# A change to a kernel

A Trainium2 kernel in raw Bass. Each change is traced through the code before it is run; then its result is given, and at the end why.

## The inputs

From the reference program:

~~~python
kernel_name = 'mk_decoder_preln_d4_seqx_r8_a0a6e4'
~~~

The reference program's inputs, by name, type and shape:

~~~text
x: float32 [16, 128, 128]
ctx_1024: float32 [16, 128, 128]
fside_SxS2_0: float32 [128, 128]
L0_attn_W_attn: float32 [128, 384]
L0_attn_W_proj: float32 [128, 128]
L0_xattn_ifgate_w: float32 [16, 384]
L0_xattn_ifgate_b: float32 [16]
L0_xattn_outnorm_w: float32 [128]
L0_ffn_w_gate: float32 [128, 8]
L0_ffn_w_noise: float32 [128, 8]
L0_ffn_Wd: float32 [8, 128, 64]
L0_ffn_bd: float32 [8, 64]
L0_ffn_Wu: float32 [8, 64, 128]
L0_ffn_bu: float32 [8, 128]
L1_attn_rotation_params: float32 [16, 8]
L1_attn_entangle_params: float32 [16, 8]
L1_xattn_ln_g: float32 [128]
L1_xattn_ln_b: float32 [128]
L1_xattn_cln_g: float32 [128]
L1_xattn_cln_b: float32 [128]
L1_xattn_Wq: float32 [128, 1024]
L1_xattn_Wkv: float32 [128, 128]
L1_xattn_Wo: float32 [1024, 128]
L1_xattn_Wff1: float32 [128, 1024]
L1_xattn_Wff2: float32 [512, 128]
L1_ffn_W1: float32 [512, 128]
L1_ffn_b1: float32 [512]
L1_ffn_W2: float32 [128, 512]
L1_ffn_b2: float32 [128]
L1_ffn_scale: float32 []
L2_attn_W_in: float32 [128, 512]
L2_attn_conv_w: float32 [256, 1, 4]
L2_attn_conv_b: float32 [256]
L2_attn_W_x: float32 [256, 96]
L2_attn_W_dt: float32 [64, 256]
L2_attn_b_dt: float32 [256]
L2_attn_A_log: float32 [256, 16]
L2_attn_D_param: float32 [256]
L2_attn_W_out: float32 [256, 128]
L2_xattn_W_q: float32 [128, 1024]
L2_xattn_W_k: float32 [128, 1024]
L2_xattn_W_v: float32 [128, 1024]
L2_xattn_W_out: float32 [1024, 128]
L2_xattn_b_out: float32 [128]
L2_ffn_w_gate: float32 [352, 128]
L2_ffn_w_up: float32 [352, 128]
L2_ffn_w_down: float32 [128, 352]
L3_attn_Wq: float32 [128, 512]
L3_attn_bq: float32 [512]
L3_attn_Wk: float32 [128, 512]
L3_attn_bk: float32 [512]
L3_attn_Wv: float32 [128, 512]
L3_attn_bv: float32 [512]
L3_attn_Wo: float32 [512, 128]
L3_attn_bo: float32 [128]
L3_attn_alpha: float32 [8, 64]
L3_attn_aug_param: float32 [1, 8, 64]
L3_attn_ln_scale: float32 [128]
L3_attn_ln_bias: float32 [128]
L3_xattn_w: float32 [1, 1, 128]
L3_xattn_u: float32 [1, 1, 128]
L3_ffn_gate_w: float32 [14, 128]
L3_ffn_w1: float32 [14, 128, 256]
L3_ffn_b1: float32 [14, 256]
L3_ffn_w2: float32 [14, 256, 128]
L3_ffn_b2: float32 [14, 128]
~~~

## The kernel

This version passes the check below. Parts that the changes do not touch are left out, as marked.

~~~python
from contextlib import ExitStack
import numpy as np
import concourse.bass as bass
from concourse import mybir
from concourse.alu_op_type import AluOpType as ALU
F32 = mybir.dt.float32
BF16 = mybir.dt.bfloat16
U32 = mybir.dt.uint32
I32 = mybir.dt.int32
ACT = mybir.ActivationFunctionType
AX = mybir.AxisListType
P = 128
NB = 16
D = 128
QUAD = 4
NQ = NB // QUAD
TOK = NB * P
QT = QUAD * P
# ... lines 19 to 46 left out
def whole(x):
    return isinstance(x, int)
def after(eng, sem, value):
    if whole(value) and value <= 0:
        return
    eng.wait_ge(sem, value)
def heads4(ap):
    return ap.rearrange("p (h k) -> p h k", h=4)
# ... lines 55 to 63 left out
class Scope:
    def __init__(self, nc, G, tag):
        self.nc, self.G, self.tag, self.stack, self.sems = nc, G, tag, ExitStack(), []
# ... lines 67 to 72 left out
    def sb(self, name, shape, dt=F32):
        return self.stack.enter_context(self.nc.sbuf_tensor(f"{self.tag}_{name}", shape, dt))
    def sem(self, name):
        handle = self.nc.alloc_semaphore(f"{self.tag}_{name}")
        self.sems.append(handle)
        return handle
# ... lines 79 to 88 left out
class Link:
    def __init__(self, eng, sem, base=0):
        self.eng, self.sem, self.base, self.n = eng, sem, base, 0
    def __call__(self, ins):
        self.n += 1
        ins.then_inc(self.sem, 1)
        self.eng.wait_ge(self.sem, self.base + self.n)
    def note(self, ins):
        self.n += 1
        ins.then_inc(self.sem, 1)
    def catch(self):
        self.eng.wait_ge(self.sem, self.base + self.n)
def row_stats(nc, s, src, eps):
# ... lines 102 to 108 left out
    own, ready, rstd, exponent = s.sem("stats_own"), s.sem("var_ready"), s.sem("rstd"), s.sem("exponent")
# ... lines 110 to 115 left out
        both, apart, spread, apart2 = (small[:, n, bs] for n in range(4))
# ... lines 117 to 131 left out
def layernorm(nc, G, tag, weights, src=None, outT=None, eps=1e-5, gT=None, bT=None, also=None, fetch=None, more=()):
    src = src or (lambda b: G.x[:, b, :])
    outT = G.xnT if outT is None else outT
    first, G.started = not G.started, True
    spent, G.spent = G.spent, []
    for handle in G.cleared:
        nc.release_semaphore(handle)
    G.cleared = []
    with Scope(nc, G, f"ln_{tag}") as s:
        mean, rs, rstd, stats_of, rstd_of = row_stats(nc, s, src, eps)
        normed, turned, stored = (s.sem(n) for n in ("normed", "turned", "stored"))
        block = s.block()
        @block.sync
        def _(sp):
            if fetch:
                for group in EARLY:
                    sp.wait_ge(G.loaded[group], 16)
                sp.dma_start(G.pack[fetch], G.aps[fetch]).then_inc(G.loaded[fetch], 16)
            clear_spent(nc, G, sp, spent)
            for group in (weights, *more) if weights else ():
                sp.wait_ge(G.loaded[group], 16)
        @block.vector
        def _(dve):
            for half in range(2):
                if first:
                    dve.wait_ge(G.loaded[f"x{half}"], 16)
                stats_of(dve, half)
            for b in range(NB):
                if b % (NB // 2) == 0:
                    dve.wait_ge(rstd, 1 + b // (NB // 2))
                view, dst = src(b), G.xn[:, b, :]
                if len(view.shape) == 3:
                    dst = dst.rearrange("p (h d) -> p h d", h=view.shape[1])
                nc.vector.tensor_scalar(dst, view, mean[:, b:b + 1], rs[:, b:b + 1], ALU.subtract, ALU.mult)\
                  .then_inc(normed, 1)
            if first:
                small_constants(nc, G, dve)
            if also:
                dve.wait_ge(G.loaded[weights], 16)
                also(dve)
        @block.gpsimd
        def _(pool):
            for half in range(2):
                rstd_of(pool, half)
        @block.tensor
        def _(pe):
            if first:
                pe.wait_ge(G.loaded["const"], 16)
            for q in range(NQ):
                pe.wait_ge(normed, QUAD * (q + 1))
                for j in range(QUAD):
                    mm = nc.tensor.transpose(G.ps[:, q, j * P:(j + 1) * P], G.xn[:, q * QUAD + j, :], G.c["ident"])
                mm.then_inc(turned, 1)
        @block.scalar
        def _(act):
            for q in range(NQ):
                act.wait_ge(turned, q + 1)
                dst, bank = outT[:, q * QUAD:(q + 1) * QUAD, :], heads4(G.ps[:, q, :])
                if gT is None:
                    nc.scalar.copy(dst, bank).then_inc(stored, 1)
                else:
                    nc.scalar.activation(dst, bank, ACT.Identity, bias=bT, scale=gT).then_inc(stored, 1)
# ... lines 194 to 201 left out
def attention(nc, G, cfg):
# ... lines 203 to 208 left out
    with Scope(nc, G, cfg.tag) as s:
# ... lines 210 to 214 left out
        biased = s.sb("biased", [P, 2, 512]) if cfg.bias else None
# ... lines 216 to 226 left out
        sem_names = ("src_ready", "k_copied", "k_ready", "scored", "bias_added", "maxed", "exped", "turned", "copied", "summed",
                     "p_made", "e_made", "normed", "own", "added")
        (src_ready, k_copied, k_ready, scored, bias_added, maxed, exped, turned, copied, summed, p_made, e_made,
         normed, own, added) = (s.sem(n) for n in sem_names)
        bank = lambda *ns: [G.ps[:, n, :] for n in ns]
# ... lines 232 to 239 left out
        p_free = [s.sem(f"p_free{j}") for j in range(len(PB))]
        e_free = [s.sem(f"e_free{j}") for j in range(len(EB))]
# ... lines 242 to 252 left out
        block = s.block()
        @block.tensor
        def _(pe):
# ... lines 256 to 273 left out
            def turn(u, hg):
# ... lines 275 to 279 left out
                mm.then_inc(turned, 1)
            def times_v(u, hg, b, slot):
# ... lines 282 to 294 left out
                mm.then_inc(summed, 1)
            def project(n, b, slot):
                name, bank = cfg.proj[n][0], of(PB, n)
                wait_read(pe, p_free, n_proj, b, n, [n % len(PB)])
                if name == "qk":
                    tokens = cfg.kvT[:, b, :]
                    nc.tensor.matmul(bank[:, 0:P], cfg.w["q"], tokens, start=True, stop=True)
                    mm = nc.tensor.matmul(bank[:, P:2 * P], cfg.w["k"], tokens, start=True, stop=True)
                elif name in ("q0", "q1", "k0", "k1"):
                    w = cfg.w[name[0]]
                    tokens = G.xnT if name[0] == "q" else cfg.kvT
# ... lines 306 to 407 left out
        def _(dve):
            def body(i, k):
                b, slot = 2 * i + k, k % 2
                for hg, t, live in steps(i, k):
# ... lines 412 to 422 left out
                    if live(t - LAG_T):
                        u, par = t - LAG_T, (hg - LAG_T) % 2
                        dve.wait_ge(turned, u + 1)
# ... lines 426 to 432 left out
                    if hg == LAG_V - 1 and live(t - HG):
                        dve.wait_ge(summed, HG * b)
# ... lines 435 to 447 left out
                        if not n_end:
                            dve.wait_ge(normed, b)
                            nc.vector.tensor_tensor(G.x[:, b - 1, :], G.x[:, b - 1, :], o_sb, ALU.add)\
                              .then_inc(added, 1)
# ... lines 452 to 516 left out
def l1_attn(nc, G):
    w = G.w["l1_attn"]
    with Scope(nc, G, "l1_attn_in") as s:
        q_scale = s.sb("q_scale", [P, 1])
        own = s.sem("own")
# ... lines 522 to 524 left out
        attention(nc, G, Heads(tag="l1_attn", dv=8, narrow=True, v_cols=0, kvT=G.xnT, proj=[], end=[], reader={}, w={},
                               q_scale=q_scale[:]))
# ... lines 527 to 541 left out
def swiglu(nc, G, w):
    CH = 4
    with Scope(nc, G, "swiglu") as s:
        gate = s.sb("gate", [P, 2, QT])
        hidden = s.sb("hidden", [P, CH, QT])
        made, gated, multiplied, out_made, added = (s.sem(n) for n in ("made", "gated", "multiplied", "out_made", "added"))
        block = s.block()
        @block.tensor
        def _(pe):
            with pe.Fori(0, NQ) as q:
                tokens = G.xnT[:, bass.ds(q * QUAD, QUAD), :]
                for c in range(CH):
                    if c < 2:
                        pe.wait_ge(multiplied, CH * q)
                    else:
                        pe.wait_ge(multiplied, CH * q + c - 1)
                    nc.tensor.matmul(G.ps[:, 2 * (c % 2), :], w["wff1"][:, (CH + c) * P:(CH + c + 1) * P], tokens,
                                     start=True, stop=True)
                    nc.tensor.matmul(G.ps[:, 2 * (c % 2) + 1, :], w["wff1"][:, c * P:(c + 1) * P], tokens,
                                     start=True, stop=True).then_inc(made, 1)
                pe.wait_ge(multiplied, CH * (q + 1))
                pe.wait_ge(added, q)
                for j in range(QUAD):
                    for c in range(CH):
                        mm = nc.tensor.matmul(G.ps[:, 4, j * P:(j + 1) * P], hidden[:, c, j * P:(j + 1) * P],
                                              w["wff2"][:, c * P:(c + 1) * P], start=c == 0, stop=c == CH - 1)
                mm.then_inc(out_made, 1)
        @block.scalar
        def _(act):
            with act.Fori(0, NQ) as q:
                for c in range(CH):
                    act.wait_ge(made, CH * q + c + 1)
                    if c < 2:
                        act.wait_ge(multiplied, CH * q)
                    else:
                        act.wait_ge(multiplied, CH * q + c - 1)
                    nc.scalar.activation(gate[:, c % 2, :], G.ps[:, 2 * (c % 2), :], ACT.Silu).then_inc(gated, 1)
        @block.vector
        def _(dve):
            with dve.Fori(0, NQ) as q:
                for c in range(CH):
                    dve.wait_ge(gated, CH * q + c + 1)
                    dve.wait_ge(out_made, q)
                    nc.vector.tensor_tensor(hidden[:, c, :], gate[:, c % 2, :], G.ps[:, 2 * (c % 2) + 1, :],
                                            ALU.mult).then_inc(multiplied, 1)
                dve.wait_ge(out_made, q + 1)
                x = G.x[:, bass.ds(q * QUAD, QUAD), :]
                nc.vector.tensor_tensor(x, x, heads4(G.ps[:, 4, :]), ALU.add).then_inc(added, 1)
def l1_ffn(nc, G):
# ... lines 591 to 593 left out
    with Scope(nc, G, "l1_ffn") as s:
# ... lines 595 to 598 left out
        w1 = s.sb("w1", [P, 2, 512])
        w2 = s.sb("w2", [P, 2, 512])
        hT = s.sb("hT", [P, 2, 512])
        zeroed, shifted, staged, low1, low2, w1_set, w2_set, h_made, gelued, out_made, added = (
            s.sem(n) for n in ("zeroed", "shifted", "staged", "low1", "low2", "w1_set", "w2_set", "h_made", "gelued",
                               "out_made", "added"))
        block = s.block()
        @block.sync
        def _(sp):
            sp.wait_ge(zeroed, 1)
            sp.dma_start(moved[1:K, :, :], G.xn[0:K - 1, :, :]).then_inc(shifted, 16)
        @block.gpsimd
        def _(pool):
            nc.gpsimd.memset(moved[:], 0.0).then_inc(zeroed, 1)
            pool.wait_ge(shifted, 16)
            def body(i, k):
                b, slot = 2 * i + k, k % 2
                if whole(b) and b >= NB:
                    return
                after(pool, low2, b - 1)
                nc.gpsimd.tensor_copy(odd[:, slot, :], G.xn[0:K, b, :])
                nc.gpsimd.tensor_tensor(even1[:, slot, :].rearrange("p (i a) -> p i a", i=4),
                                        moved[:, b, :].unsqueeze(1).broadcast_to([K, 4, D]),
                                        along(G.c["pairs"][0:K, 0:4], [K, 4, D]), ALU.mult)
                nc.gpsimd.tensor_tensor(
                    even2[:, slot, :].rearrange("k (r i p) -> k r i p", r=4, i=4),
                    moved[:, b, :].rearrange("k (p r) -> k r p", r=4).unsqueeze(2).broadcast_to([K, 4, 4, 32]),
                    along(G.c["pairs"][0:K, 4:8], [K, 4, 32]).unsqueeze(1).broadcast_to([K, 4, 4, 32]),
                    ALU.mult).then_inc(staged, 1)
            bodies(pool, body)
        @block.tensor
        def _(pe):
            def body(i, k):
# ... lines 632 to 639 left out
                if before:
                    pe.wait_ge(gelued, b)
# ... lines 642 to 645 left out
                    nc.tensor.matmul(G.ps[:, 4, 0:P], G.c["ones_row"], w["b2"], start=False, stop=True).then_inc(out_made, 1)
                if now:
# ... lines 648 to 652 left out
                    mm.then_inc(h_made, 1)
            bodies(pe, body)
        @block.vector
        def _(dve):
            def body(i, k):
                b, slot = 2 * i + k, k % 2
                now, before = not whole(b) or b < NB, not whole(b) or b > 0
                if now:
                    dve.wait_ge(low1, b + 1)
                    after(dve, h_made, b - 1)
                    nc.vector.scalar_tensor_tensor(w1[:, slot, :], G.ps[:, 0, :], w["scale"], w["w1"], ALU.mult,
                                                   ALU.add).then_inc(w1_set, 1)
                    dve.wait_ge(low2, b + 1)
                    after(dve, out_made, b - 1)
                    nc.vector.scalar_tensor_tensor(w2[:, slot, :], G.ps[:, 1, :], w["scale"], w["w2"], ALU.mult,
                                                   ALU.add).then_inc(w2_set, 1)
                if before:
                    dve.wait_ge(out_made, b)
                    nc.vector.tensor_tensor(G.x[:, b - 1, :], G.x[:, b - 1, :], G.ps[:, 4, 0:P], ALU.add)                      .then_inc(added, 1)
            bodies(dve, body)
        @block.scalar
        def _(act):
            def body(i, k):
                b, slot = 2 * i + k, k % 2
                if whole(b) and b >= NB:
                    return
                act.wait_ge(h_made, b + 1)
                after(act, out_made, b - 1)
                for c in range(4):
                    ins = nc.scalar.activation(hT[:, slot, c * P:(c + 1) * P], G.ps[:, 2 + slot, c * P:(c + 1) * P],
                                               ACT.Gelu, bias=w["b1"][:, c:c + 1])
                ins.then_inc(gelued, 1)
            bodies(act, body)
def l2_xattn(nc, G):
    w = G.w["l2_xattn"]
    with Scope(nc, G, "l2_xattn_in") as s:
        bias = s.sb("bias", [P, 16, P])
        own = s.sem("own")
# ... lines 691 to 723 left out
def l0_moe(nc, G):
    w = G.w["l0_moe"]
    E, CH = 8, 4
    layernorm(nc, G, "l0_moe", "l0_moe")
    with Scope(nc, G, "l0_moe") as s:
# ... lines 729 to 732 left out
        gates = s.sb("gates", [P, NB, E])
        total = s.sb("total", [P, NB])
        gatesT = s.sb("gatesT", [E, NB, P])
# ... lines 736 to 738 left out
        (scored, own, shifted, exped, gates_set, turned, gatesT_set, staged, made, relued, multiplied, out_made,
         added) = (s.sem(n) for n in ("scored", "own", "shifted", "exped", "gates_set", "turned", "gatesT_set",
                                      "staged", "made", "relued", "multiplied", "out_made", "added"))
        block = s.block()
        @block.tensor
        def _(pe):
# ... lines 745 to 747 left out
            pe.wait_ge(gates_set, 1)
            for b in range(NB):
                mm = nc.tensor.transpose(G.ps[0:E, 4 + b // 4, (b % 4) * P:(b % 4 + 1) * P], gates[:, b, :], G.c["ident"])
            mm.then_inc(turned, 1)
            pe.wait_ge(gatesT_set, 1)
            with pe.Fori(0, NQ // 2) as i:
                for k in range(2):
                    q = 2 * i + k
                    tokens = G.xnT[:, bass.ds(q * QUAD, QUAD), :]
                    for c in range(CH):
# ... lines 758 to 762 left out
                        nc.tensor.matmul(G.ps[:, 2 * (c % 2) + 1, :], G.c["sel_e"][:, c * P:(c + 1) * P],
                                         gatesT[:, bass.ds(q * QUAD, QUAD), :], start=True, stop=True).then_inc(made, 1)
                    pe.wait_ge(multiplied, CH * (q + 1))
                    pe.wait_ge(staged, q + 1)
                    pe.wait_ge(added, q)
# ... lines 768 to 775 left out
        def _(act):
            act.wait_ge(shifted, 1)
            nc.scalar.activation(weight[:], work[:, 0, :, :], ACT.Exp).then_inc(exped, 1)
            act.wait_ge(turned, 1)
            nc.scalar.copy(gatesT[:].rearrange("p b t -> p (b t)"),
                           G.ps[0:E, 4:8, :].rearrange("p b t -> p (b t)")).then_inc(gatesT_set, 1)
            with act.Fori(0, NQ // 2) as i:
                for k in range(2):
                    q = 2 * i + k
                    for c in range(CH):
                        act.wait_ge(made, CH * q + c + 1)
                        for_slot = CH * 2 * i if k == 0 and c < 2 else CH * q + c - 1
                        act.wait_ge(multiplied, for_slot)
                        nc.scalar.activation(hidden[:, c % 2, :], G.ps[:, 2 * (c % 2), :], ACT.Relu,
                                             bias=w["bd"][:, c:c + 1]).then_inc(relued, 1)
        @block.vector
        def _(dve):
            dve.wait_ge(scored, 1)
            link0 = Link(dve, own)
            link0(nc.vector.tensor_copy(logits[:].rearrange("p b e -> p (b e)"), G.ps[:, 0, 0:NB * E]))
            link = top_two(nc, dve, s.sem("own_top"), G, logits[:], top8[:], work[:], gates[:], E)
            nc.vector.tensor_tensor(work[:, 0, :, :], logits[:], along(top8[:, :, 0], [P, NB, E]), ALU.subtract)              .then_inc(shifted, 1)
            dve.wait_ge(exped, 1)
            link(nc.vector.tensor_tensor(gates[:], gates[:], weight[:], ALU.mult))
            link(nc.vector.tensor_reduce(total[:], gates[:], AX.X, ALU.add))
            link(nc.vector.reciprocal(total[:], total[:]))
            link(nc.vector.tensor_scalar(total[:], total[:], 0.5, None, ALU.mult))
            nc.vector.tensor_tensor(gates[:], gates[:], along(total[:], [P, NB, E]), ALU.mult).then_inc(gates_set, 1)
            with dve.Fori(0, NQ // 2) as i:
                for k in range(2):
# ... lines 806 to 812 left out
                    x = G.x[:, bass.ds(q * QUAD, QUAD), :]
                    nc.vector.tensor_tensor(x, x, heads4(G.ps[:, 4, :]), ALU.add).then_inc(added, 1)
        @block.gpsimd
        def _(pool):
            pool.wait_ge(gatesT_set, 1)
            with pool.Fori(0, NQ // 2) as i:
                for k in range(2):
                    q = 2 * i + k
                    pool.wait_ge(out_made, 2 * i)
                    nc.gpsimd.tensor_copy(gatesT_q[:, k, :].rearrange("p (b t) -> p b t", b=QUAD),
                                          gatesT[:, bass.ds(q * QUAD, QUAD), :]).then_inc(staged, 1)
def l0_mlstm(nc, G):
    w = G.w["l0_mlstm"]
    H, DH, CAP = 8, 16, 15.0
    W = DH + 1
    layernorm(nc, G, "l0_mlstm", "l0_mlstm", more=("ctxT", "ctx1"))
    with Scope(nc, G, "l0_mlstm") as s:
# ... lines 830 to 833 left out
        gates = s.sb("gates", [P, 2, NB, H])
# ... lines 835 to 849 left out
        (wkv_set, gates_made, gates_copied, gates_turned, gates_set, logs_set, own, rows_set, floor_set, cols_turned,
         cols_set, staged, m_staged, q_ready, e_made, s_made, exped, multiplied, summed, o_read, ms_set, rrms_set,
         added, exponent) = (s.sem(n) for n in (
             "wkv_set", "gates_made", "gates_copied", "gates_turned", "gates_set", "logs_set", "own", "rows_set",
             "floor_set", "cols_turned", "cols_set", "staged", "m_staged", "q_ready", "e_made", "s_made", "exped",
             "multiplied", "summed", "o_read", "ms_set", "rrms_set", "added", "exponent"))
        block = s.block()
        @block.tensor
        def _(pe):
            pe.wait_ge(wkv_set, 1)
            for b in range(NB):
                out = G.ps[:, 6, b * 2 * H:(b + 1) * 2 * H]
                nc.tensor.matmul(out, G.xnT[:, b, :], w["wg"][:, 0:2 * H], start=True, stop=False)
# ... lines 863 to 865 left out
            for n in range(2):
                mm = nc.tensor.transpose(G.ps[:, 7, n * P:(n + 1) * P], gates[:, n, :, :].rearrange("p b h -> p (b h)"),
                                         G.c["ident"])
# ... lines 869 to 871 left out
            for n, row in enumerate((a_row, neg_m, floor_row)):
                mm = nc.tensor.transpose(G.ps[:, 6, n * P:(n + 1) * P], row[:], G.c["ident"])
            mm.then_inc(cols_turned, 1)
            def times_v(b, step, slot):
# ... lines 876 to 883 left out
                mm.then_inc(summed, 1)
            def body(i, k):
                b, slot = 2 * i + k, k % 2
                now, before = not whole(b) or b < NB, not whole(b) or b > 0
                for step in range(2):
                    t = 2 * b + step
                    if now:
# ... lines 891 to 897 left out
                        for g in range(4):
                            h = 4 * step + g
                            mm = nc.tensor.matmul(G.ps[:, step, g * P:(g + 1) * P],
                                                  m_one[:, slot, h:h + 1].broadcast_to([P, P]), G.c["ident"],
# ... lines 902 to 913 left out
        def _(act):
            act.wait_ge(gates_made, 1)
            nc.scalar.copy(gates[:].rearrange("p g b h -> p b g h"),
# ... lines 917 to 919 left out
            for n, gate in enumerate((gate_f, gate_i)):
                nc.scalar.activation(gate[:], G.ps[:, 7, (1 - n) * P:(2 - n) * P], ACT.Tanh, bias=bias15[:, 1 - n:2 - n],
                                     scale=1.0 / CAP).then_inc(gates_set, 1)
            act.wait_ge(gates_set, 1)
            nc.scalar.activation(gate_f[:], gate_f[:], ACT.Exp, scale=-CAP).then_inc(gates_set, 1)
            act.wait_ge(gates_set, 3)
# ... lines 926 to 931 left out
            def stage(b, slot):
                nc.scalar.copy(k_one[:, slot, :], G.ctxT[:, b, :])
                nc.scalar.copy(q_one[:, slot, :], G.xnT[:, b, :]).then_inc(staged, 1)
            def body(i, k):
                b, slot = 2 * i + k, k % 2
                if whole(b) and b >= NB:
                    return
                for step in range(2):
# ... lines 940 to 947 left out
                    if step == 0 and (not whole(b) or b + 1 < NB):
# ... lines 949 to 954 left out
        def _(dve):
# ... lines 956 to 961 left out
            dve.wait_ge(gates_set, 2)
# ... lines 963 to 984 left out
            def add(b):
# ... lines 986 to 990 left out
                nc.vector.tensor_tensor(G.x[:, b, :], G.x[:, b, :], flat, ALU.add).then_inc(added, 1)
                dve.wait_ge(added, b + 1)
            def body(i, k):
                b, slot = 2 * i + k, k % 2
                now, before = not whole(b) or b < NB, not whole(b) or b > 0
                for step in range(2):
                    t = 2 * b + step
                    if now:
                        dve.wait_ge(exped, t + 1)
                        dve.wait_ge(s_made, t + 1)
                        after(dve, summed, t - 1)
                        nc.vector.tensor_tensor(weights[:, step, :], G.ps[:, 2 + step, :], decay[:, step, :], ALU.mult)\
                          .then_inc(multiplied, 1)
                    if before and step == 0:
                        if not whole(b) or b > 1:
                            add(b - 2)
                        dve.wait_ge(summed, 2 * b)
# ... lines 1008 to 1010 left out
            with dve.Fori(1, NB // 2) as i:
# ... lines 1012 to 1016 left out
        def _(pool):
# ... lines 1018 to 1020 left out
            def stage(b, slot):
# ... lines 1022 to 1024 left out
                for step in range(2):
                    nc.gpsimd.tensor_tensor(heads4(q_head[:, slot, step, :]),
# ... lines 1027 to 1029 left out
            def body(i, k):
                b, slot = 2 * i + k, k % 2
                if not whole(b) or b + 1 < NB:
                    stage(b + 1, 1 - slot)
                if not whole(b) or b > 0:
                    pool.wait_ge(ms_set, b)
                    after(pool, added, b - 1)
# ... lines 1037 to 1039 left out
def l2_mamba(nc, G):
# ... lines 1041 to 1043 left out
    with Scope(nc, G, "l2_mamba") as s:
# ... lines 1045 to 1061 left out
        (zeroed, a_set, s1_made, s1_read, own, conv_set, xc_set, dtx_set, bc_split, bc_made, c_copied, dA_set, dBx_set, h_set,
         hc_set, y_summed, y_set, out_made, added) = (s.sem(n) for n in (
             "zeroed", "a_set", "s1_made", "s1_read", "own", "conv_set", "xc_set", "dtx_set", "bc_split", "bc_made", "c_copied",
             "dA_set", "dBx_set", "h_set", "hc_set", "y_summed", "y_set", "out_made", "added"))
        N1 = 7
        M = 2 * NS
        block = s.block()
        bank4 = lambda n: heads4(G.ps[:, n, :])
        @block.tensor
        def _(pe):
            with pe.Fori(0, NQ) as q:
                tokens = G.xnT[:, bass.ds(q * QUAD, QUAD), :]
                def room(p):
                    pe.wait_ge(s1_read, N1 * q + max(p - 1, 0))
                for p in range(4):
                    room(p)
                    nc.tensor.matmul(G.ps[:, 6 + p % 2, :], w["w_in"][:, p * P:(p + 1) * P], tokens, start=True, stop=True)\
# ... lines 1079 to 1090 left out
                def spread(n):
                    pe.wait_ge(dBx_set, M * q + max(2 * (n - 1), 0))
                    pe.wait_ge(c_copied, NS * q + max(n - 1, 0))
                    if n == 0:
                        pe.wait_ge(added, q)
# ... lines 1096 to 1100 left out
                def sum_states(n):
                    for half in range(2):
# ... lines 1103 to 1106 left out
                        nc.tensor.matmul(G.ps[:, 4 + half, :], G.c["ident"], hc[:, n % 2, half, :], start=n == 0,
# ... lines 1108 to 1121 left out
        def _(act):
            nc.scalar.activation(A[:].rearrange("p a n -> p (a n)"), w["a_log"], ACT.Exp).then_inc(a_set, 1)
            act.wait_ge(zeroed, 1)
            with act.Fori(0, NQ) as q:
# ... lines 1126 to 1156 left out
        def _(dve):
# ... lines 1158 to 1162 left out
            with dve.Fori(0, NQ) as q:
# ... lines 1164 to 1214 left out
                x = G.x[:, bass.ds(q * QUAD, QUAD), :]
                nc.vector.tensor_tensor(x, x, bank4(0), ALU.add).then_inc(added, 1)
        @block.gpsimd
        def _(pool):
            nc.gpsimd.memset(xp[:], 0.0)
            nc.gpsimd.memset(dA[:], 0.0)
            nc.gpsimd.memset(dBx[:], 0.0).then_inc(zeroed, 1)
            with pool.Fori(0, NQ) as q:
                for n in range(NS):
                    pool.wait_ge(c_copied, NS * q + n + 1)
                    for half in range(2):
                        m = 2 * n + half
                        pool.wait_ge(h_set, M * q + m + 1)
                        pool.wait_ge(y_summed, M * q + max(m - 3, 0))
                        nc.gpsimd.tensor_tensor(heads4(hc[:, n % 2, half, :]), h[:, n % 2, half, :, 1:],
                                                c_sb[:, n % 2, :, :], ALU.mult).then_inc(hc_set, 1)
# ... lines 1231 to 1238 left out
    link(v.tensor_reduce(scale, src, AX.X, ALU.max, apply_absolute_value=True))
# ... lines 1240 to 1247 left out
def l2_ffn(nc, G):
    w = G.w["l2_ffn"]
    I = 352
    CH = [(0, 128), (128, 128), (256, 96)]
    layernorm(nc, G, "l2_ffn", "l2_ffn")
    with Scope(nc, G, "l2_ffn") as s:
# ... lines 1254 to 1260 left out
        gate = s.sb("gate", [P, 2, I])
        hid = s.sb("hid", [P, QUAD, I])
        hidT = s.sb("hidT", [P, 2, 3, P])
        (own, w_rounded, x_rounded, h_rounded, w_turned, w_copied, x_turned, x_copied, gu_made, gated, h_made, h_turned,
         h_copied, out_made, added) = (s.sem(n) for n in (
             "own", "w_rounded", "x_rounded", "h_rounded", "w_turned", "w_copied", "x_turned", "x_copied", "gu_made",
             "gated", "h_made", "h_turned", "h_copied", "out_made", "added"))
        block = s.block()
# ... lines 1269 to 1271 left out
        def _(dve):
# ... lines 1273 to 1276 left out
            def round_x(q, link):
                src = G.xn[:, bass.ds(q * QUAD, QUAD), :].rearrange("p b (n k) -> p (b n) k", k=FP4)
                after(dve, x_turned, q)
                fp4(nc, link, src, blocks(xq[:].rearrange("p b d -> p (b d)")), work, small, x_rounded)
            def body(q, ahead):
                link = Link(dve, own, AHEAD + FP4_LINKS * (2 * q if ahead else NQ - 2 + q))
                for j in range(QUAD):
                    dve.wait_ge(gated, QUAD * q + j + 1)
                    after(dve, h_turned, QUAD * q)
                    nc.vector.tensor_tensor(hid[:, j, :], gate[:, j % 2, :], G.ps[:, 2 + 2 * (j % 2), 0:I], ALU.mult)\
                      .then_inc(h_made, 1)
                dve.wait_ge(h_made, QUAD * (q + 1))
# ... lines 1289 to 1295 left out
                x = G.x[:, bass.ds(q * QUAD, QUAD), :]
                nc.vector.tensor_tensor(x, x, heads4(G.ps[:, 6, :]), ALU.add).then_inc(added, 1)
# ... lines 1298 to 1302 left out
            with dve.Fori(0, NQ - 2) as q:
                body(q, True)
            for q in range(NQ - 2, NQ):
                body(q, False)
        @block.tensor
        def _(pe):
            pe.wait_ge(w_rounded, 1)
            for n, wt in enumerate((w["wg"], w["wu"])):
                for c, (lo, rows) in enumerate(CH):
                    nc.tensor.transpose(G.ps[:, n, c * P:c * P + rows], wt[0:rows, c * P:(c + 1) * P],
                                        G.c["ident"][0:rows, 0:rows])
            for c, (lo, rows) in enumerate(CH):
                mm = nc.tensor.transpose(G.ps[0:rows, 2, c * P:(c + 1) * P], w["wd"][:, lo:lo + rows], G.c["ident"])
            mm.then_inc(w_turned, 1)
            pe.wait_ge(w_copied, 1)
            def turn_x(q):
                pe.wait_ge(x_rounded, q + 1)
                for j in range(QUAD):
                    mm = nc.tensor.transpose(G.ps[:, 0, j * P:(j + 1) * P], xq[:, j, :], G.c["ident"])
                mm.then_inc(x_turned, 1)
                pe.wait_ge(x_copied, q + 1)
            def gate_up(q, js):
                for j in js:
                    after(pe, h_made, QUAD * q + j - 1)
# ... lines 1327 to 1330 left out
            def down(q):
                pe.wait_ge(h_rounded, q + 1)
                after(pe, added, q)
                def turn(j):
                    pe.wait_ge(h_copied, QUAD * q + max(j - 1, 0))
                    for c, (lo, rows) in enumerate(CH):
                        mm = nc.tensor.transpose(G.ps[0:rows, (5, 7)[j % 2], c * P:(c + 1) * P], hid[:, j, lo:lo + rows],
                                                 G.c["ident"])
# ... lines 1339 to 1350 left out
            with pe.Fori(0, NQ - 1) as q:
# ... lines 1352 to 1355 left out
            down(NQ - 1)
        @block.scalar
        def _(act):
# ... lines 1359 to 1362 left out
            def silu(q, js):
                for j in js:
                    act.wait_ge(gu_made, QUAD * q + j + 1)
                    after(act, h_made, QUAD * q + j - 1)
                    nc.scalar.activation(gate[:, j % 2, :], G.ps[:, 1 + 2 * (j % 2), 0:I], ACT.Silu).then_inc(gated, 1)
# ... lines 1368 to 1381 left out
            with act.Fori(0, NQ - 1) as q:
# ... lines 1383 to 1386 left out
            take_hidden(NQ - 1)
def l3_attn(nc, G):
    w = G.w["l3_attn"]
    H, DH, CH = 8, 64, 4
    layernorm(nc, G, "l3_attn", "l3_attn")
    with Scope(nc, G, "l3_attn") as s:
# ... lines 1393 to 1410 left out
        both, apart, spread, mean, ve, rs = (small[:, n, :] for n in range(6))
        neg_half = s.sb("neg_half", [P, QUAD])
        (own, dec_set, q_made, q_set, qk_set, s_made, s_copied, s_turned, shifted, exped, p_set, p_turned, p_copied,
         v_made, p_made, v_set, fed_set, aug_set, prod_set, o_set, out_made, out_copied, keep_set, var_ready, rstd, added,
         exponent) = (s.sem(n) for n in (
             "own", "dec_set", "q_made", "q_set", "qk_set", "s_made", "s_copied", "s_turned", "shifted", "exped", "p_set",
             "p_turned", "p_copied", "v_made", "p_made", "v_set", "fed_set", "aug_set", "prod_set", "o_set", "out_made",
             "out_copied", "keep_set", "var_ready", "rstd", "added", "exponent"))
        Q_BANK, K_BANK, S_BANK, T_BANK, V_BANK, P_BANK, O_BANK = (0, 1), (2, 3), 4, 5, (6, 0), (7, 1), 3
        block = s.block()
        def quads(eng, body):
            body(0)
            with eng.Fori(1, NQ) as q:
                body(q)
        @block.tensor
        def _(pe):
# ... lines 1427 to 1434 left out
            def body(q):
                tokens = G.xnT[:, bass.ds(q * QUAD, QUAD), :]
                after(pe, fed_set, CH * q)
                after(pe, out_copied, q - 1)
                for c in range(CH):
                    after(pe, qk_set, CH * q + max(c - 1, 0))
                    nc.tensor.matmul(G.ps[:, Q_BANK[c % 2], :], w["wq"][:, c * P:(c + 1) * P], tokens, start=True, stop=True)
                    nc.tensor.matmul(G.ps[:, K_BANK[c % 2], :], w["wk"][:, c * P:(c + 1) * P], tokens, start=True, stop=True)\
# ... lines 1443 to 1448 left out
                if not whole(q) or q > 0:
                    project(q - 1)
                pe.wait_ge(s_copied, q + 1)
                for j in range(QUAD):
                    mm = nc.tensor.matmul(G.ps[:, T_BANK, j * H:(j + 1) * H], s_row[:, j * P:(j + 1) * P],
                                          G.c["ident"][0:H, 0:H], start=True, stop=True)
                mm.then_inc(s_turned, 1)
                def v(c):
                    after(pe, fed_set, CH * q + max(c - 1, 0))
                    nc.tensor.matmul(G.ps[:, V_BANK[c % 2], :], w["wv"][:, c * P:(c + 1) * P], tokens, start=True, stop=True)\
# ... lines 1459 to 1462 left out
                for j in range(QUAD):
                    mm = nc.tensor.transpose(G.ps[0:H, T_BANK, j * P:(j + 1) * P], probs[:, j, :], G.c["ident"])
# ... lines 1465 to 1472 left out
            project(NQ - 1)
        @block.scalar
        def _(act):
            def take_out(q):
                act.wait_ge(out_made, q + 1)
                after(act, added, q)
                nc.scalar.copy(out[:], heads4(G.ps[:, O_BANK, :])).then_inc(out_copied, 1)
            def body(q):
                for c in range(CH):
                    act.wait_ge(q_made, CH * q + c + 1)
                    if not whole(q):
# ... lines 1484 to 1488 left out
                if not whole(q):
# ... lines 1490 to 1505 left out
            take_out(NQ - 1)
        @block.vector
        def _(dve):
# ... lines 1509 to 1519 left out
            def own_link(q, n):
                return Link(dve, own, base + PER * q + (PER_LN * (q - 1) if not whole(q) or q > 0 else 0) + n)
# ... lines 1522 to 1533 left out
            def add(link, q):
# ... lines 1535 to 1541 left out
                x = G.x[:, bass.ds(q * QUAD, QUAD), :]
                nc.vector.tensor_tensor(x, x, out[:], ALU.add).then_inc(added, 1)
            def body(q):
                later = not whole(q)
# ... lines 1546 to 1578 left out
            link = own_link(NQ, 0)
            stats(link, NQ - 1)
            add(link, NQ - 1)
        @block.gpsimd
        def _(pool):
            nc.gpsimd.memset(neg_half[:], -0.5).then_inc(exponent, 1)
            pool.wait_ge(exponent, 1)
            with pool.Fori(0, NQ) as q:
                pool.wait_ge(var_ready, q + 1)
                nc.gpsimd.tensor_tensor(rs, ve, neg_half[:], ALU.pow).then_inc(rstd, 1)
def l3_rwkv(nc, G):
# ... lines 1590 to 1592 left out
    with Scope(nc, G, "l3_rwkv") as s:
# ... lines 1594 to 1604 left out
        (own, zeroed, ew_set, keep_set, r_set, cur_set, kv_set, scanned, wkv_set, turned, added) = (s.sem(n) for n in (
            "own", "zeroed", "ew_set", "keep_set", "r_set", "cur_set", "kv_set", "scanned", "wkv_set", "turned", "added"))
        block = s.block()
        def pairs(eng, body):
            with eng.Fori(0, NQ // 2) as i:
# ... lines 1610 to 1612 left out
        def _(act):
            nc.scalar.activation(r[:], G.xnT[:], ACT.Sigmoid).then_inc(r_set, 1)
            nc.scalar.activation(ew[:], w["w"], ACT.Exp).then_inc(ew_set, 1)
            act.wait_ge(zeroed, 1)
            def body(q, slot, i):
                keys = G.ctxT[:, bass.ds(q * QUAD, QUAD), :]
                act.wait_ge(wkv_set, 2 * i)
                nc.scalar.activation(ek[:, slot, :, 1:1 + P], keys, ACT.Exp)
                nc.scalar.activation(cur[:, slot, :, :], keys, ACT.Exp, bias=w["u"]).then_inc(cur_set, 1)
            pairs(act, body)
        @block.gpsimd
        def _(pool):
            nc.gpsimd.memset(ek[:], 0.0)
            nc.gpsimd.memset(ekv[:], 0.0).then_inc(zeroed, 1)
            pool.wait_ge(zeroed, 1)
            def body(q, slot, i):
                values = G.ctxT[:, bass.ds(q * QUAD, QUAD), :]
                pool.wait_ge(cur_set, q + 1)
                nc.gpsimd.tensor_tensor(ekv[:, slot, :, 1:1 + P], ek[:, slot, :, 1:1 + P], values, ALU.mult)
                nc.gpsimd.tensor_tensor(cur_v[:, slot, :, :], cur[:, slot, :, :], values, ALU.mult).then_inc(kv_set, 1)
            pairs(pool, body)
        @block.vector
        def _(dve):
# ... lines 1636 to 1643 left out
            def body(q, slot, i):
# ... lines 1645 to 1649 left out
                                                           flat(data[:, slot, :, :])[:, ::step], 0.0, ALU.mult, ALU.add))
                link.catch()
                link.note(nc.vector.tensor_tensor(num[:], a_f[:, :, 0:P], a_b[:, :, 2:2 + P], ALU.add))
                link(nc.vector.tensor_tensor(den[:], b_f[:, :, 0:P], b_b[:, :, 2:2 + P], ALU.add))
                link.note(nc.vector.tensor_tensor(num[:], num[:], cur_v[:, slot, :, :], ALU.add))
                link(nc.vector.tensor_tensor(den[:], den[:], cur[:, slot, :, :], ALU.add))
                link(nc.vector.reciprocal(den[:], den[:]))
                dve.wait_ge(turned, 2 * i)
                link(nc.vector.tensor_tensor(num[:], num[:], den[:], ALU.mult))
                nc.vector.tensor_tensor(wkv[:, slot, :, :], num[:], r[:, bass.ds(q * QUAD, QUAD), :], ALU.mult)\
                  .then_inc(wkv_set, 1)
                dve.wait_ge(turned, q + 1)
                x = G.x[:, bass.ds(q * QUAD, QUAD), :]
                nc.vector.tensor_tensor(x, x, heads4(G.ps[:, slot, :]), ALU.add).then_inc(added, 1)
            pairs(dve, body)
        @block.tensor
        def _(pe):
            def body(q, slot, i):
                pe.wait_ge(wkv_set, q + 1)
                pe.wait_ge(added, 2 * i)
                for j in range(QUAD):
                    mm = nc.tensor.transpose(G.ps[:, slot, j * P:(j + 1) * P], wkv[:, slot, j, :], G.c["ident"])
                mm.then_inc(turned, 1)
            pairs(pe, body)
def l3_moe(nc, G):
    w = G.w["l3_moe"]
    E, CH = 14, 2
    layernorm(nc, G, "l3_moe", "l3_moe")
    with Scope(nc, G, "l3_moe") as s:
        logits = s.sb("logits", [P, NB, E])
        probs = s.sb("probs", [P, NB, E])
        top8 = s.sb("top8", [P, NB, 8])
        work = s.sb("work", [P, 4, NB, E])
# ... lines 1683 to 1720 stand in the diff
                                                  hidden[:, e % 2, c, j * P:(j + 1) * P],
# ... lines 1722 to 1732 stand in the diff
            nc.scalar.activation(probs[:], logits[:], ACT.Exp).then_inc(exped, 1)
            act.wait_ge(turned, 1)
            nc.scalar.copy(gatesT[:].rearrange("p b t -> p (b t)"),
                           G.ps[0:E, 4:8, :].rearrange("p b t -> p (b t)")).then_inc(gatesT_set, 1)
            with act.Fori(0, NQ) as q:
                for e in range(E):
                    act.wait_ge(h_made, E * q + e + 1)
                    act.wait_ge(y_made, E * q + max(e - 1, 0))
                    for c in range(CH):
                        ins = nc.scalar.activation(hidden[:, e % 2, c, :], G.ps[:, 2 * (e % 2) + c, :], ACT.Gelu,
                                                   bias=w["b1"][:, e * CH + c:e * CH + c + 1])
                    ins.then_inc(gelued, 1)
        @block.vector
        def _(dve):
# ... lines 1747 to 1753 stand in the diff
            link(nc.vector.tensor_reduce(total[:], probs[:], AX.X, ALU.add))
            link(nc.vector.reciprocal(total[:], total[:]))
            link(nc.vector.tensor_tensor(probs[:], probs[:], by_row(total[:]), ALU.mult))
            best = top_two(nc, dve, own_top, G, probs[:], top8[:], work[:], gates[:], E)
            best(nc.vector.tensor_tensor(gates[:], gates[:], probs[:], ALU.mult))
            best(nc.vector.tensor_tensor(total[:], top8[:, :, 0], top8[:, :, 1], ALU.add))
# ... lines 1760 to 1769 stand in the diff
                    dve.wait_ge(y_made, E * q + e + 1)
                    dve.wait_ge(summed, QUAD * (E * q + e))
                    for j in range(QUAD):
                        b = q * QUAD + j
                        nc.vector.scalar_tensor_tensor(G.xn[:, b, :], G.ps[:, 4 + e % 2, j * P:(j + 1) * P],
                                                       gates[:, b, e:e + 1], G.xn[:, b, :], ALU.mult, ALU.add)\
# ... lines 1776 to 1781 stand in the diff
                nc.vector.tensor_tensor(G.x[:, quad, :], G.x[:, quad, :], G.xn[:, quad, :], ALU.add).then_inc(added, 1)
def load(nc, G, aps):
    @G.first.sync
    def _(sp):
        half = NB // 2
        for n in range(2):
            sp.dma_start(G.x[:, n * half:(n + 1) * half, :], aps["x"][:, n * half:(n + 1) * half, :])\
              .then_inc(G.loaded[f"x{n}"], 16)
        for group in LAYOUT:
            if group == "l3_moe":
                continue
            sp.dma_start(G.pack[group], aps[group]).then_inc(G.loaded[group], 16)
            if group == "l0_attn":
                sp.dma_start(G.ctxT[:], aps["ctxT"]).then_inc(G.loaded["ctxT"], 16)
                sp.dma_start(G.ctx1[:], aps["ctx1"]).then_inc(G.loaded["ctx1"], 16)
def small_constants(nc, G, dve):
    dve.wait_ge(G.loaded["const"], 16)
    nc.vector.memset(G.ones[:], 1.0)
    nc.vector.tensor_copy(G.ident_bf[:], G.c["ident"])
    nc.vector.tensor_copy(G.rows3_bf[:], G.c["rows3"])
    nc.vector.tensor_copy(G.mask_qk_bf[:], G.c["mask_qk"])
    nc.vector.tensor_copy(G.mask_kq_bf[:], G.c["mask_kq"])
def store(nc, G, out):
    with Scope(nc, G, "store") as s:
        stored = s.sem("stored")
        block = s.block()
        @block.sync
        def _(sp):
            sp.dma_start(out, G.x[:]).then_inc(stored, 16)
            sp.wait_ge(stored, 16)
SUBLAYERS = [l0_attn, l0_mlstm, l0_moe, l1_attn, l1_xattn, l1_ffn, l2_mamba, l2_xattn, l2_ffn, l3_attn, l3_rwkv, l3_moe]
class State:
    def __init__(self):
        self.pack, self.w, self.loaded, self.spent, self.cleared, self.started = {}, {}, {}, [], [], False
def program(nc, aps, out, sublayers=None):
    stack = ExitStack()
    with stack:
        G = State()
        def sb(name, shape, dt=F32):
            return stack.enter_context(nc.sbuf_tensor(name, shape, dt))
        G.x = sb("x", [P, NB, D])
        G.xn = sb("xn", [P, NB, D])
        G.xnT = sb("xnT", [P, NB, P])
        G.ctxT = sb("ctxT", [P, NB, P])
        G.ctx1 = sb("ctx1", [P, NB, 8 * 17])
        G.aps = aps
        G.ones = sb("ones", [P, 512])
        G.ident_bf = sb("ident_bf", [P, P], BF16)
        G.rows3_bf = sb("rows3_bf", [96, 32], BF16)
        G.mask_qk_bf = sb("mask_qk_bf", [P, P], BF16)
        G.mask_kq_bf = sb("mask_kq_bf", [P, P], BF16)
# ... lines 1833 to 1846 left out
        G.c = G.w["const"]
        G.c["ones_row"] = G.ones[0:1, 0:P]
        G.ps = stack.enter_context(nc.psum_tensor("ps", [P, 8, 512], F32))
        with nc.Block() as first:
            G.first = first
# ... lines 1852 to 1855 left out
def constants():
# ... lines 1857 to 1868 left out
    return dict(ident=np.eye(P), mask_qk=later, mask_kq=later.T, decay=decay.T, heads=heads, heads16=heads16, sel_e=sel_e,
# ... lines 1870 to 1879 left out
def laid_out(a):
# ... lines 1881 to 1883 left out
    gates = a["L0_xattn_ifgate_w"]
    L["l0_mlstm"] = dict(wg=by_rows(gates.T), bias=np.tile(a["L0_xattn_ifgate_b"].reshape(2, 8), (1, NB)).T,
# ... lines 1886 to 1894 left out
    L["l1_ffn"] = dict(w1=a["L1_ffn_W1"].T, b1=by_feature(a["L1_ffn_b1"]), w2=by_rows(a["L1_ffn_W2"].T),
                       b2=a["L1_ffn_b2"][None, :], scale=np.broadcast_to(a["L1_ffn_scale"], (P, 1)))
# ... lines 1897 to 1914 left out
    L["l3_moe"] = dict(gate=a["L3_ffn_gate_w"].T, w1=a["L3_ffn_w1"].transpose(1, 0, 2).reshape(D, -1),
                       b1=by_feature(a["L3_ffn_b1"]), w2=by_rows(a["L3_ffn_w2"].reshape(-1, D)), b2=a["L3_ffn_b2"])
# ... lines 1917 to 1943 left out
~~~

## The check

Each version is built for the chip and then run in the instruction-level simulator with its race detector on. The run must end, and the outputs must be finite and agree with the reference within bounds. A version can fail by a data race, a semaphore race, a deadlock, NaN or inf, wrong values, a read of memory that it has not written, or a refusal by the build. The simulator fills memory that was never written with NaN and refuses most reads of bytes that still belong to an earlier tile. The race detector takes semaphore waits and drains, with what follows from them, as order. Queue order serves between TensorE's matmuls and transposes, except in the row-tile case below; on another engine it does not order a compute instruction's write after an earlier compute instruction's read, whatever the distance. It also counts as data races, when nothing orders them, two engines on one PSUM bank and 32-partition quadrant, reads included; two matmuls from different row tiles of one tiling mode into one bank and quadrant; and two Pool instructions in which different Q7 cores both read or both write the same 16 partitions, the cores being counted from each operand's start partition. A wait on an engine's compute instruction covers its earlier compute instructions. Most reads of SBUF or PSUM bytes last written under another tensor's name are refused, padding included.

## Change 1, to the kernel above

~~~diff
--- before.py
+++ after.py
@@ -1683,38 +1683,35 @@
         gates = s.sb("gates", [P, NB, E])
         total = s.sb("total", [P, NB])
         gatesT = s.sb("gatesT", [E, NB, P])
+        gates_one = s.sb("gates_one", [E, QUAD, P])
         hidden = s.sb("hidden", [P, 2, CH, QT])
         (scored, own, own_top, shifted, exped, gates_set, turned, gatesT_set, biased, h_made, gelued, y_made, summed,
-         clipped, added) = (s.sem(n) for n in (
+         clipped, added, gated_copied, bias_made) = (s.sem(n) for n in (
              "scored", "own", "own_top", "shifted", "exped", "gates_set", "turned", "gatesT_set", "biased", "h_made",
-             "gelued", "y_made", "summed", "clipped", "added"))
+             "gelued", "y_made", "summed", "clipped", "added", "gated_copied", "bias_made"))
         block = s.block()
         @block.tensor
         def _(pe):
             for b in range(NB):
-                mm = nc.tensor.matmul(G.ps[:, 0, b * E:(b + 1) * E], G.xnT[:, b, :], w["gate"], start=True, stop=True)
+                mm = nc.tensor.matmul(G.ps[:, 7, b * E:(b + 1) * E], G.xnT[:, b, :], w["gate"], start=True, stop=True)
             mm.then_inc(scored, 1)
-            pe.wait_ge(gates_set, 1)
-            for b in range(NB):
-                mm = nc.tensor.transpose(G.ps[0:E, 4 + b // 4, (b % 4) * P:(b % 4 + 1) * P], gates[:, b, :], G.c["ident"])
-            mm.then_inc(turned, 1)
-            pe.wait_ge(gatesT_set, 1)
-            for b in range(NB):
-                mm = nc.tensor.matmul(G.ps[:, 4 + b // 4, (b % 4) * P:(b % 4 + 1) * P], gatesT[:, b, :], w["b2"],
-                                      start=True, stop=True)
-            mm.then_inc(turned, 1)
-            pe.wait_ge(biased, 1)
-            with pe.Fori(0, NQ) as q:
-                tokens = G.xnT[:, bass.ds(q * QUAD, QUAD), :]
-                def first(e):
-                    pe.wait_ge(gelued, E * q + max(e - 1, 0))
-                    for c in range(CH):
-                        mm = nc.tensor.matmul(G.ps[:, 2 * (e % 2) + c, :], w["w1"][:, (e * CH + c) * P:(e * CH + c + 1) * P],
-                                              tokens, start=True, stop=True)
-                    mm.then_inc(h_made, 1)
+            def first(q, e):
+                after(pe, gelued, E * q + max(e - 1, 0))
+                for c in range(CH):
+                    mm = nc.tensor.matmul(G.ps[:, 2 * (e % 2) + c, :], w["w1"][:, (e * CH + c) * P:(e * CH + c + 1) * P],
+                                          G.xnT[:, bass.ds(q * QUAD, QUAD), :], start=True, stop=True)
+                mm.then_inc(h_made, 1)
+            def turn_gates():
+                pe.wait_ge(gates_set, 1)
+                for b in range(NB):
+                    mm = nc.tensor.transpose(G.ps[0:E, 4 + b // 4, (b % 4) * P:(b % 4 + 1) * P], gates[:, b, :],
+                                             G.c["ident"])
+                mm.then_inc(turned, 1)
+                pe.wait_ge(gatesT_set, 1)
+            def experts(q):
                 def second(e):
                     pe.wait_ge(gelued, E * q + e + 1)
-                    pe.wait_ge(summed, QUAD * (E * q + max(e - 1, 0)))
+                    after(pe, summed, QUAD * (E * q + max(e - 1, 0)))
                     for j in range(QUAD):
                         for c in range(CH):
                             mm = nc.tensor.matmul(G.ps[:, 4 + e % 2, j * P:(j + 1) * P],
@@ -1722,11 +1719,30 @@
                                                   w["w2"][:, (e * CH + c) * D:(e * CH + c + 1) * D], start=c == 0,
                                                   stop=c == CH - 1)
                     mm.then_inc(y_made, 1)
-                first(0)
+                if not whole(q):
+                    first(q, 0)
+                    first(q, 1)
                 for e in range(E):
-                    if e + 1 < E:
-                        first(e + 1)
                     second(e)
+                    if e + 2 < E:
+                        first(q, e + 2)
+                after(pe, biased, q)
+                after(pe, gated_copied, q + 1)
+                for j in range(QUAD):
+                    mm = nc.tensor.matmul(G.ps[:, 6, j * P:(j + 1) * P], gates_one[:, j, :], w["b2"], start=True, stop=True)
+                mm.then_inc(bias_made, 1)
+            first(0, 0)
+            first(0, 1)
+            turn_gates()
+            experts(0)
+            with pe.Fori(1, NQ) as q:
+                experts(q)
+        @block.gpsimd
+        def _(pool):
+            pool.wait_ge(gatesT_set, 1)
+            with pool.Fori(0, NQ) as q:
+                pool.wait_ge(bias_made, q)
+                nc.gpsimd.tensor_copy(gates_one[:], gatesT[:, bass.ds(q * QUAD, QUAD), :]).then_inc(gated_copied, 1)
         @block.scalar
         def _(act):
             act.wait_ge(shifted, 1)
@@ -1747,7 +1763,7 @@
             dve.wait_ge(scored, 1)
             link = Link(dve, own)
             by_row = lambda a: along(a, [P, NB, E])
-            ps_logits = G.ps[:, 0, 0:NB * E].rearrange("p (b e) -> p b e", e=E)
+            ps_logits = G.ps[:, 7, 0:NB * E].rearrange("p (b e) -> p b e", e=E)
             link(nc.vector.tensor_reduce(total[:], ps_logits, AX.X, ALU.max))
             nc.vector.tensor_tensor(logits[:], ps_logits, by_row(total[:]), ALU.subtract).then_inc(shifted, 1)
             dve.wait_ge(exped, 1)
@@ -1760,10 +1776,6 @@
             best(nc.vector.tensor_scalar(total[:], total[:], 1e-10, None, ALU.max))
             best(nc.vector.reciprocal(total[:], total[:]))
             nc.vector.tensor_tensor(gates[:], gates[:], by_row(total[:]), ALU.mult).then_inc(gates_set, 1)
-            dve.wait_ge(turned, 2)
-            nc.vector.tensor_tensor(G.xn[:].rearrange("p b d -> p (b d)"), G.xn[:].rearrange("p b d -> p (b d)"),
-                                    G.ps[:, 4:8, :].rearrange("p b d -> p (b d)"), ALU.add).then_inc(biased, 1)
-            dve.wait_ge(biased, 1)
             dve.wait_ge(gates_set, 1)
             with dve.Fori(0, NQ) as q:
                 for e in range(E):
@@ -1776,6 +1788,9 @@
                           .then_inc(summed, 1)
                 quad = bass.ds(q * QUAD, QUAD)
                 dve.wait_ge(summed, QUAD * E * (q + 1))
+                dve.wait_ge(bias_made, q + 1)
+                nc.vector.tensor_tensor(G.xn[:, quad, :], G.xn[:, quad, :], heads4(G.ps[:, 6, :]), ALU.add).then_inc(biased, 1)
+                dve.wait_ge(biased, q + 1)
                 nc.vector.tensor_scalar(G.xn[:, quad, :], G.xn[:, quad, :], 100.0, -100.0, ALU.min, ALU.max)\
                   .then_inc(clipped, 1)
                 dve.wait_ge(clipped, q + 1)
~~~

### Trace

1. The hunks, in the diff's order.
 - Allocation: new `gates_one` [14, 4, 128] fp32; new semaphores `gated_copied` and `bias_made`.
 - PE start: logits move from bank 0 to bank 7. The block that multiplied `gatesT` by `b2` into banks 4-7, and the wait `pe.wait_ge(biased, 1)`, go. `first` moves out of the loop and takes q; `turn_gates` and `experts` become functions.
 - PE experts: `first` now runs two experts ahead; a bias matmul goes into bank 6 for each quad; quad 0 is peeled.
 - New Pool block: copies a quad of `gatesT` into `gates_one`.
 - DVE: `ps_logits` reads bank 7; the whole-tensor bias add after `turned` 2 is gone; a per-quad add from bank 6 comes before the clip.

2. Names and shapes. The tuple ends `clipped, added, gated_copied, bias_made` and the string list ends in the same order, so each handle gets its own name. `gates_one` adds 4·128·4 = 2048 bytes per partition. The pack sizes are in omitted lines, so no total can be formed; this scope's printed tensors (hidden 8192, gatesT 8192, work 3584 and several of 896 or less) are small.

3. Logits in bank 7. NB·E = 16·14 = 224 columns, under 512. Each matmul is a complete group with `start=True, stop=True`, so clearing bits for later groups leaves finished data alone. DVE waits `scored` 1, then reads bank 7 in the reduce and the subtract. Could `turn_gates` overwrite bank 7 (b = 12..15) during those reads? It waits `gates_set` 1, a DVE increment after both reads, and a wait on an engine's compute instruction covers its earlier compute instructions. Closed.

4. Early `first(0, 0)` and `first(0, 1)`. With q = 0 the `after(pe, gelued, 0)` calls emit nothing. They fill banks 0, 1 and banks 2, 3, while DVE reads bank 7 only, so no bank is shared. That is what the move of the logits achieves. The last users of banks 0-3 were the layernorm's ACT reads, in an earlier Scope and block; the weights were waited there by `sp.wait_ge(G.loaded[group], 16)`. The code that ends a Scope is among omitted lines, but the old kernel wrote bank 0 straight after the same boundary, and banks 0-3 have the same layernorm readers.

5. Could the early issue deadlock ACT? ACT runs `shifted` 1, Exp, `turned` 1, the copy to `gatesT`, and then the loop on `h_made`. PE issues the two firsts without waiting, then waits `gates_set`, which depends on DVE and the Exp. Neither needs `gelued`. PE increments `turned`, ACT copies and increments `gatesT_set`, and PE goes on. No cycle.

6. The lookahead, q = 0. `second(0)` waits `gelued` 1 and writes bank 4, whose transposes ACT has read (`gatesT_set` waited). Then `first(0, 2)` waits `gelued` 1 and overwrites banks 0, 1, which are expert 0's: its gelu has finished. Middle: after `second(6)`, `first(0, 8)` waits `gelued` 7, expert 6's gelu, the right bank parity. Last: after `second(11)`, `first(0, 13)` waits `gelued` 12. The order of `h_made` increments is 0, 1, 2, ..., 13, as ACT's `E * q + e + 1` expects.

7. Does ACT still have room in `hidden`? Expert e uses slot e % 2 and waits `y_made` ≥ 14q + max(e−1, 0). For e = 2 that is 1, so `second(0)` has read slot 0. For e = 13 it is 12, expert 11's. PE can reach those seconds: `second(e)` needs only gelu e and `summed` for e − 2. Closed for progress as well.

8. Quad boundary, q = 1. `first(1, 0)` and `first(1, 1)` wait `gelued` 14; every prior gelu has read banks 0-3. ACT e = 0 and e = 1 wait `y_made` 14, all of the prior quad. `second(0)` waits `summed` 56 = 4·14, so bank 4 is drained; `second(1)` waits 56 too, covering bank 5 from expert 13. At q = 3 the same expressions give 42 and 168. The peeled quad and `pe.Fori(1, NQ)` give four quads in all.

9. Bias operands. Who writes `gates_one` first? Pool, after `gatesT_set` 1: `tensor_copy` over [14, 4, 128] from SBUF to SBUF, legal for GpSimd. PE waits `gated_copied` q + 1, so the first read follows the first full write under that name. The slices `gates_one[:, j, :]` (14 by 128) and `w["b2"]` (14 by 128) give [128, 128] at j·128, filling bank 6's 512 columns. All have K = 14 starting at partition 0, so only one row tile of that mode writes the bank.

10. Reuse of `gates_one`. Pool trip q waits `bias_made` q: 0, 1, 2, 3. Trip 1 overwrites only after quad 0's bias matmuls have completed, the increment being on the last one, and TensorE matmuls complete in program order, as the Trainium skill's TensorE page states. Successive Pool writes are ordered by the same chain.

11. Bank 6. Quad 0's matmuls follow the transposes into bank 6 and ACT's read, closed by `gatesT_set`. For q ≥ 1 PE waits `biased` q, DVE's q-th add. DVE reads after `bias_made` q + 1. Does that create a cycle at q = 1? PE wants `biased` 1; DVE gets there after `summed` 56 and `bias_made` 1, both already within PE's quad 0. No cycle.

12. DVE neighbours. The stt of expert e + 1 reads `G.xn[:, b, :]` written by expert e; `summed` QUAD·(14q + e) orders it. The bias add follows `summed` 56(q + 1); the clip follows `biased` q + 1; the x add follows `clipped` q + 1. With the old bias add removed, the initial `G.xn` is the layernorm's output, finished in an earlier block. `gates` is still covered by `dve.wait_ge(gates_set, 1)`. The add has at most one PSUM input.

13. Values. Old: normalised row, plus bias, plus experts, then clip to ±100. New: row, plus experts, plus bias, then the same clip. Only rounding order changes. Each quad's gates come from the same `q * QUAD` slice in Pool and tokens.

14. Semaphore races. `biased`, `bias_made` and `gated_copied` each have a single incrementing engine, and each wait value is reached in order by that engine's chain. Dropping `turned` 2 leaves only ACT's wait for 1.

15. Forecast. No fault stands. The riskiest new access is PE's early write of banks 0-3 during the gating, closed by the logits' move to bank 7; next is bank 6's rewrite, closed by `after(pe, biased, q)`. What remains is the omitted space and Scope code. The version should pass.

Verdict before the run: it passes the check (chance of passing: 90 in 100).

### Result

The version passed the check.

## Why change 1 passed

A near version failed with a data race:

~~~text
PsumBankConflict: PSUM bank conflict (core 0): DVE READ(ps) and the earlier PE WRITE(ps) both use PSUM bank 0, partitions 0-31, and nothing orders them: the earlier instruction is PE instruction #5503 and engine DVE is only synchronized with PE instructions through #5502.
Prior Instruction I-9754 :  PE Matmult out=[dt.float32@ps_set:[[4096, 128], [1, 512]]] in=[dt.float32@xnT_set:[[2048, 128], [1, 512]], dt.float32@w_early_set+14:[[7338, 128], [1, 128]]] start_tensor_calc=True stop_tensor_calc=True tile_size=(128, 128) tile_position=(0, 0) 
[cut]
~~~

From that version to this one:

~~~diff
--- before.py
+++ after.py
@@ -1694,5 +1694,5 @@
         def _(pe):
             for b in range(NB):
-                mm = nc.tensor.matmul(G.ps[:, 0, b * E:(b + 1) * E], G.xnT[:, b, :], w["gate"], start=True, stop=True)
+                mm = nc.tensor.matmul(G.ps[:, 7, b * E:(b + 1) * E], G.xnT[:, b, :], w["gate"], start=True, stop=True)
             mm.then_inc(scored, 1)
             def first(q, e):
@@ -1764,5 +1764,5 @@
             link = Link(dve, own)
             by_row = lambda a: along(a, [P, NB, E])
-            ps_logits = G.ps[:, 0, 0:NB * E].rearrange("p (b e) -> p b e", e=E)
+            ps_logits = G.ps[:, 7, 0:NB * E].rearrange("p (b e) -> p b e", e=E)
             link(nc.vector.tensor_reduce(total[:], ps_logits, AX.X, ALU.max))
             nc.vector.tensor_tensor(logits[:], ps_logits, by_row(total[:]), ALU.subtract).then_inc(shifted, 1)
~~~

The riskiest place is the early `first(0, 0)` and `first(0, 1)`. They are issued right after the logits matmuls, and `after(pe, gelued, 0)` emits no wait there. They write banks 0-1 and 2-3 while DVE, released by `scored` 1, is still reading the logits.

This version keeps the logits in bank 7, through `G.ps[:, 7, b * E:(b + 1) * E]` and `ps_logits = G.ps[:, 7, 0:NB * E]`. The next bank 7 write is a transpose in `turn_gates()`, behind `pe.wait_ge(gates_set, 1)`. That DVE increment follows both reads of `ps_logits`.

The near version differs only in using bank 0 for those two lines. Its message names a PE write of 512 columns from `xnT` and `w_early_set+14`, against a DVE read of bank 0. Offset 14 fits `w1` just after the 14 gate columns, so likely expert 0's first matmul. DVE was synchronized only through #5502, likely the last logits matmul; the write is #5503.

In the kernel before the change, `pe.wait_ge(gates_set, 1)` preceded every expert matmul, so bank 0 was safe.

The deciding rule is in the check, the message and the Trainium skill's PSUM page: two engines must not use one bank and quadrant unordered. That page reports a hardware error for it.

The trace in hindsight. Steps 3 and 4 decided it: the first names `gates_set` 1 as the guard of bank 7, the second notes that the early matmuls leave that bank alone. Step 12 is false in one value: it gives `summed` QUAD·(14q + e) as the wait that orders the stt of expert e + 1, but by `dve.wait_ge(summed, QUAD * (E * q + e))` that is expert e's own wait and covers only experts up to e − 1. Expert e + 1 waits for QUAD·(14q + e + 1), so the order that the step concludes still holds. The recounted values hold: 224 logits columns, `gelued` 7 and 12, `summed` 56 and 168, and 2048 bytes for `gates_one`. Step 4 leaned on omitted Scope code for the block boundary, and step 2 could form no space total. The pass settles both doubts for the build and the simulator; no chip run was shown.

To carry over. When matmuls are moved ahead of a wait, check that the PSUM banks they write are not ones another engine still reads behind that wait, as with the logits here; a bank moved away needs its own next writer checked too.
